# A change to a kernel

A Trainium2 kernel in Tile for eight cores. Each change is traced through the code before it is run; then its result is given, and at the end why.

## The reference

~~~python
import numpy as np
import jax
import jax.numpy as jnp
def _softmax(x, axis=-1):
    return jax.nn.softmax(x, axis=axis)
def _gelu(x):
    return jax.nn.gelu(x, approximate=True)
def _silu(x):
    return jax.nn.silu(x)
def _sigmoid(x):
    return jax.nn.sigmoid(x)
def _layernorm(x, axis=-1, eps=1e-05):
    m = jnp.mean(x, axis=axis, keepdims=True)
    v = jnp.var(x, axis=axis, keepdims=True)
    return (x - m) / jnp.sqrt(v + eps)
def _scatter_add(tgt, idx, src, axis=0):
    return tgt.at[idx].add(src)
def _segment_sum(src, seg, n):
    return jax.ops.segment_sum(src, seg, n)
kernel_name = 'mk_xattn_ffn_d1_seqx_r8_d5d75f'
def setup_float32(seed: int=0):
    np.random.seed(seed)
    _w = jnp.asarray
    def _rec_inputs():
        import jax
        import jax.numpy as jnp
        _rk = jax.random.key(0)
        x = -0.0002928 + 1 * jax.random.normal(jax.random.fold_in(_rk, 1), (8, 56, 128), jnp.float32)
        _lenS = 56 - jax.random.randint(jax.random.fold_in(_rk, 7), (8,), 0, max(1, 56 // 4) + 1, jnp.int32)
        _lenS2 = 1500 - jax.random.randint(jax.random.fold_in(_rk, 8), (8,), 0, max(1, 1500 // 4) + 1, jnp.int32)
        _ctx_1024P = jax.random.normal(jax.random.fold_in(_rk, 11), (8, 16, 128), jnp.float32)
        _ctx_1024c = jax.random.dirichlet(jax.random.fold_in(_rk, 511), 0.3 * jnp.ones((16,), jnp.float32), (8, 1500))
        _ctx_1024t = jnp.einsum('bsk,bkd->bsd', _ctx_1024c, _ctx_1024P)
        _ctx_1024t = _ctx_1024t * jax.lax.rsqrt(jnp.mean(jnp.square(_ctx_1024t)) + 1e-12) * 0.953939
        ctx_1024 = -1.39393e-06 + 0.999914 * (_ctx_1024t + 0.3 * jax.random.normal(jax.random.fold_in(_rk, 611), (8, 1500, 128), jnp.float32))
        return (x, ctx_1024)
    x, ctx_1024 = _rec_inputs()
    def _L0_xattn_setup():
        import jax, jax.numpy as jnp
        import numpy as np
        HEADS = 16
        DIM_HEAD = 64
        QUERY_DIM = 128
        INNER = HEADS * DIM_HEAD
        SCALE = DIM_HEAD ** (-0.5)
        key = jax.random.key(0)
        ks = jax.random.split(key, 6)
        B, N, M = (2, 256, 256)
        x = jax.random.normal(ks[0], (B, N, QUERY_DIM), dtype=jnp.float32)
        context = jax.random.normal(ks[1], (B, M, QUERY_DIM), dtype=jnp.float32)
        s = QUERY_DIM ** (-0.5)
        Wq = jax.random.normal(ks[2], (QUERY_DIM, INNER), dtype=jnp.float32) * s
        Wk = jax.random.normal(ks[3], (QUERY_DIM, INNER), dtype=jnp.float32) * s
        Wv = jax.random.normal(ks[4], (QUERY_DIM, INNER), dtype=jnp.float32) * s
        Wo = jax.random.normal(ks[5], (INNER, QUERY_DIM), dtype=jnp.float32) * INNER ** (-0.5)
        return {'x': x, 'context': context, 'Wq': Wq, 'Wk': Wk, 'Wv': Wv, 'Wo': Wo}
    _L0_xattn_all = _L0_xattn_setup()
    _L0_xattn_in = {k: v for k, v in _L0_xattn_all.items() if k in ('Wq', 'Wk', 'Wv', 'Wo')}
    del _L0_xattn_all
    def _L0_ffn_setup():
        import jax, jax.numpy as jnp
        import numpy as np
        T, Z, D_DIM = (8, 256, 128)
        N_EXP, P_SLOT, H = (64, 32, 128)
        LN_EPS = 1e-05
        key = jax.random.key(0)
        k = jax.random.split(key, 5)
        s = 0.02
        return {'x': jax.random.normal(k[0], (T, Z, D_DIM), dtype=jnp.float32), 'phi_w': jax.random.normal(k[1], (N_EXP * P_SLOT, D_DIM), dtype=jnp.float32) * s, 'phi_b': jax.random.normal(k[2], (N_EXP * P_SLOT,), dtype=jnp.float32) * s, 'expert_w': jax.random.normal(k[3], (N_EXP, D_DIM, H), dtype=jnp.float32) * s, 'expert_b': jax.random.normal(k[4], (N_EXP, H), dtype=jnp.float32) * s}
    _L0_ffn_all = _L0_ffn_setup()
    _L0_ffn_in = {k: v for k, v in _L0_ffn_all.items() if k in ('phi_w', 'phi_b', 'expert_w', 'expert_b')}
    del _L0_ffn_all
    return {'x': x, 'ctx_1024': ctx_1024, 'L0_xattn_Wq': _L0_xattn_in['Wq'], 'L0_xattn_Wk': _L0_xattn_in['Wk'], 'L0_xattn_Wv': _L0_xattn_in['Wv'], 'L0_xattn_Wo': _L0_xattn_in['Wo'], 'L0_ffn_phi_w': _L0_ffn_in['phi_w'], 'L0_ffn_phi_b': _L0_ffn_in['phi_b'], 'L0_ffn_expert_w': _L0_ffn_in['expert_w'], 'L0_ffn_expert_b': _L0_ffn_in['expert_b']}
def reference_float32(x, ctx_1024, L0_xattn_Wq, L0_xattn_Wk, L0_xattn_Wv, L0_xattn_Wo, L0_ffn_phi_w, L0_ffn_phi_b, L0_ffn_expert_w, L0_ffn_expert_b):
    import jax
    import jax.numpy as jnp
    def _L0_xattn_ref(x, context, Wq, Wk, Wv, Wo):
        import jax, jax.numpy as jnp
        import numpy as np
        HEADS = 16
        DIM_HEAD = 64
        QUERY_DIM = 128
        INNER = HEADS * DIM_HEAD
        SCALE = DIM_HEAD ** (-0.5)
        B, N, _ = x.shape
        M = context.shape[1]
        q = (x @ Wq).reshape(B, N, HEADS, DIM_HEAD)
        k = (context @ Wk).reshape(B, M, HEADS, DIM_HEAD)
        v = (context @ Wv).reshape(B, M, HEADS, DIM_HEAD)
        sim = jnp.einsum('bihd,bjhd->bhij', q, k) * SCALE
        attn = jax.nn.softmax(sim, axis=-1)
        out = jnp.einsum('bhij,bjhd->bihd', attn, v)
        out = out.reshape(B, N, INNER)
        return out @ Wo
    def _L0_ffn_ref(x, phi_w, phi_b, expert_w, expert_b):
        import jax, jax.numpy as jnp
        import numpy as np
        T, Z, D_DIM = (8, 256, 128)
        N_EXP, P_SLOT, H = (64, 32, 128)
        LN_EPS = 1e-05
        t, z, d = x.shape
        n = expert_w.shape[0]
        p = phi_w.shape[0] // n
        logits = (jnp.einsum('tzd,ed->tze', x, phi_w) + phi_b).reshape(t, z, n, p)
        D = jax.nn.softmax(logits, axis=3)
        C = jax.nn.softmax(logits, axis=2)
        X_tilde = jnp.einsum('tznp,tzd->npd', D, x)
        X_tilde = jnp.clip(X_tilde, -33000.0, 65000.0)
        mu = jnp.mean(X_tilde, axis=-1, keepdims=True)
        var = jnp.mean(jnp.square(X_tilde - mu), axis=-1, keepdims=True)
        X_tilde = (X_tilde - mu) * jax.lax.rsqrt(var + LN_EPS)
        X_tilde = jnp.tanh(X_tilde)
        Y_tilde = jnp.einsum('npd,ndH->npH', X_tilde, expert_w) + expert_b[:, None, :]
        Y = jnp.einsum('tznp,npH->tzH', C, Y_tilde)
        return Y
    x = x + _L0_xattn_ref(_layernorm(x, axis=-1), ctx_1024, L0_xattn_Wq, L0_xattn_Wk, L0_xattn_Wv, L0_xattn_Wo)
    x = x + _L0_ffn_ref(_layernorm(x, axis=-1), L0_ffn_phi_w, L0_ffn_phi_b, L0_ffn_expert_w, L0_ffn_expert_b)
    return x
_drawn_inputs = setup_float32
def setup_float32(seed=0):
    import zlib
    import numpy as np
    out = dict(_drawn_inputs(seed))
    spreads = {}
    factors = {'L0_ffn_phi_w': 2.776, 'L0_ffn_phi_b': 29.937}
    for name, (base, spread) in spreads.items():
        noise = np.random.default_rng([zlib.crc32(name.encode()), seed]).standard_normal(out[name].shape)
        drawn = base * np.exp(spread * noise) if base else spread * noise
        out[name] = jnp.asarray(drawn.astype(out[name].dtype))
    for name, factor in factors.items():
        out[name] = (out[name] * factor).astype(out[name].dtype)
    return out
def setup_inputs():
    return {k: jnp.asarray(v).astype(jnp.bfloat16) for k, v in setup_float32(0).items()}
def reference(**inputs):
    out = reference_float32(**{k: v.astype(jnp.float32) for k, v in inputs.items()})
    return jax.tree.map(lambda v: v.astype(jnp.bfloat16), out)
~~~

## The kernel

This version passes the check below.

~~~python
import numpy as np
import ml_dtypes
import concourse.bass as bass
from concourse import mybir
AF = mybir.ActivationFunctionType
ALU = mybir.AluOpType
AX = mybir.AxisListType
F32 = mybir.dt.float32
BF = mybir.dt.bfloat16
ET_ = mybir.EngineType
EIGHT = ("core_a", "core_b", "hbm")
G = [list(range(8))]
SAFE_SUM = 1e18
def input_shard_spec():
    return {
        "x": (EIGHT, None, None),
        "ctx_1024": (EIGHT, None, None),
        "L0_ffn_phi_w": (EIGHT, None),
        "L0_ffn_phi_b": (EIGHT,),
        "L0_ffn_expert_w": (EIGHT, None, None),
        "L0_ffn_expert_b": (EIGHT, None),
    }
def consts_array():
    s = np.arange(128)
    sel = (s[:, None] % 32 == s[None, :] % 32) * 1.0
    exp_of = np.zeros((128, 256))
    for n in range(8):
        exp_of[n, 32 * n:32 * n + 32] = 1.0
    sel_n = (s[:, None] // 32 == np.arange(4)[None, :]) * 1.0
    return np.concatenate([sel, exp_of, sel_n], axis=1).astype(ml_dtypes.bfloat16)
def kernel(tc, ins, outs):
    nc = tc.nc
    V, S, P, T = nc.vector, nc.scalar, nc.gpsimd, nc.tensor
    x_d = ins["x"][0]
    ctx_d = ins["ctx_1024"][0].rearrange("(p a) d -> p a d", p=125)
    wq_d, wk_d, wv_d = ins["L0_xattn_Wq"], ins["L0_xattn_Wk"], ins["L0_xattn_Wv"]
    wo_d = ins["L0_xattn_Wo"].rearrange("(j p) d -> p j d", p=128)
    phi_d = ins["L0_ffn_phi_w"].rearrange("(b p) d -> p b d", p=128)
    ew_d = ins["L0_ffn_expert_w"].rearrange("n d h -> d n h")
    table = nc.inline_tensor(consts_array(), "consts_tab")
    out_d = outs[0].rearrange("a p d -> p a d")
    with tc.sbuf_pool(name="cst", bufs=1) as cst, tc.sbuf_pool(name="wk", bufs=1) as wk, \
            tc.sbuf_pool(name="pp", bufs=6) as ppool, \
            tc.psum_pool(name="ps", bufs=2) as ps:
        def ps_s(dt=F32):
            return ps.tile([128, 2, 512 if dt == F32 else 1024], dt, tag="s", name="ps_s")
        def ps_o(dt=F32):
            return ps.tile([128, 512 if dt == F32 else 1024], dt, tag="o", name="ps_o")
        def ps_m(dt=F32):
            return ps.tile([128, 512 if dt == F32 else 1024], dt, tag="m", name="ps_m")
        def mm(out, lhsT, rhs, start=True, stop=True, **kw):
            return T.matmul(out, lhsT=lhsT, rhs=rhs, start=start, stop=stop, **kw)
        x_sb = cst.tile([56, 128], BF, name="x_sb")
        wq = [cst.tile([128, 512], BF, name=f"wq{h}") for h in range(2)]
        wkk = [cst.tile([128, 512], BF, name=f"wk{h}") for h in range(2)]
        ctx = [cst.tile([125, 4, 128], BF, name=f"ctx{c}") for c in range(3)]
        wv = cst.tile([128, 1024], BF, name="wv")
        wo = cst.tile([128, 8, 128], BF, name="wo")
        phi = cst.tile([128, 2, 128], BF, name="phi")
        ew = cst.tile([128, 8, 128], BF, name="ew")
        eb = cst.tile([8, 128], BF, name="eb")
        phib = cst.tile([1, 256], BF, name="phib")
        phib2 = cst.tile([2, 128], BF, name="phib2")
        con = cst.tile([128, 388], BF, name="con")
        sel, exp_of, sel_n = con[:, 0:128], con[0:8, 128:384], con[:, 384:388]
        ones = cst.tile([128, 448], BF, name="ones")
        epsc = cst.tile([128, 1], F32, name="epsc")
        neghalf = cst.tile([128, 1], F32, name="neghalf")
        chk = cst.tile([128, 8], F32, name="chk")
        halves = cst.tile([128, 192], BF, name="halves")
        ident = cst.tile([128, 128], BF, name="ident")
        ph_mine = cst.tile([128, 258], BF, name="ph_mine")
        ph_all = cst.tile([128, 8, 258], BF, name="ph_all")
        xn_all = cst.tile([128, 8, 56], BF, name="xn_all")
        y0_all = cst.tile([128, 8, 128], BF, name="y0_all")
        y1_all = cst.tile([128, 8, 128], BF, name="y1_all")
        ok_all = cst.tile([128, 8, 1], BF, name="ok_all")
        it = cst.tile([1, 1], mybir.dt.int32, name="it")
        o_all = cst.tile([56, 8, 128], BF, name="o_all")
        wkT = [wk.tile([128, 4, 128], BF, name=f"wkT{h}") for h in range(2)]
        qT = [wk.tile([128, 4, 56], BF, name=f"qT{h}") for h in range(2)]
        identf = cst.tile([56, 56], F32, name="identf")
        qp = [wk.tile([128, 2, 224], BF, name=f"qp{h}") for h in range(2)]
        ctxT = [wk.tile([128, 4, 125], BF, name=f"ctxT{c}") for c in range(3)]
        oT = [wk.tile([128, 448], BF, name=f"oT{h}") for h in range(2)]
        at = [wk.tile([128, 224], BF, name=f"at{h}") for h in range(2)]
        def stats(src, tg):
            st = wk.tile([56, 6], F32, name=f"st_{tg}")
            V.bn_stats(st[:], src)
            mv = wk.tile([56, 2], F32, name=f"mv_{tg}")
            V.bn_aggr(mv[:], st[:])
            return mv
        def rstd_rows(mv, tg, dt=F32):
            ln = wk.tile([56, 1], F32, name=f"ln_{tg}")
            S.activation(ln[:], mv[:, 1:2], AF.Ln, bias=epsc[0:56, :])
            rs = wk.tile([56, 1], dt, name=f"rs_{tg}")
            S.activation(rs[:], ln[:], AF.Exp, scale=-0.5)
            return rs
        def wv_mms(pv, h, s):
            for j in range(4):
                col = (8 * h + 2 * j + s) * 64
                mm(pv[64 * s:64 * s + 64, 56 * j:56 * j + 56], wv[:, col:col + 64], oT[h][:, 224 * s + 56 * j:224 * s + 56 * j + 56])
        def wo_mms(py, h):
            if h == 0:
                mm(py[0:56, 0:128], ident[0:56, 0:56], x_sb[:], True, False)
            for j in range(4):
                mm(py[0:56, 0:128], at[h][:, 56 * j:56 * j + 56], wo[:, 4 * h + j, :], False, h == 1 and j == 3)
        def moe(cc, sems, safe, finish_attention, get_py, check_sums=None):
            tg = "s" if safe else "f"
            def tile(shape, dt, name):
                return wk.tile(shape, dt, name=f"{name}_{tg}")
            def warm(n, cols=448):
                for i in range(0 if safe else n):
                    mm(spare[0][:, 0, 0:cols], ident[:], ones[:, 0:cols])
            def bias_e(b):
                mm(pl[b][0:112, :].rearrange("p (i q n) -> p i q n", i=4, n=4), ones[0:1, 0:112],
                   phib[:, 128 * b:128 * b + 128].rearrange("o (n q) -> o q n", n=4).unsqueeze(1).to_broadcast([1, 4, 32, 4]), True, False)
            spare = [ps_s()]
            pl = [ps_o(), ps_o()]
            finish_attention()
            py = get_py()
            bias_e(0)
            bias_e(1)
            pe = ps_s()
            def bias_c(i):
                mm(pe[:, i, 0:448].rearrange("p (a t) -> p a t", a=8), ident[:],
                   ph_all[:, 4 * i:4 * i + 4, 256:258].unsqueeze(3).to_broadcast([128, 4, 2, 56]), True, False)
            bias_c(0)
            bias_c(1)
            x1 = tile([56, 128], F32, "x1")
            mv = stats(py[0:56, 0:128], "b" + tg)
            rs1 = rstd_rows(mv, "b" + tg, BF)
            S.preload_act_table_set("exp_and_others")
            xc1 = tile([56, 128], BF, "xc1")
            V.tensor_scalar(out=xc1[:], in0=py[0:56, 0:128], scalar1=mv[:, 0:1], scalar2=None, op0=ALU.subtract)
            pt = ps_m(BF)
            T.transpose(pt[:, 0:56], xc1[:], ident[0:56, 0:56])
            mm(spare[0][:, 1, 0:56], rs1[:, 0:1].to_broadcast([56, 128]), ident[0:56, 0:56])
            warm(2)
            xcT = tile([128, 56], BF, "xcT")
            V.tensor_copy(xcT[:], pt[:, 0:56])
            xn_mine = tile([128, 56], BF, "xn_mine")
            V.tensor_tensor(out=xn_mine[:], in0=xcT[:], in1=spare[0][:, 1, 0:56], op=ALU.mult)
            V.tensor_copy(x1[:], py[0:56, 0:128])
            inc = cc.remote_dma_broadcast_einops(xn_all[:], xn_mine[:], remote_sem=sems[0], repeat="R p f -> S p R f")
            cc.wait_inc(sems[0], inc, acquire=[xn_all[:]])
            xf = xn_all[:].rearrange("p r t -> p (r t)")
            if not safe:
                check_sums(0)
                check_sums(1)
            for a in range(16):
                mm(pe[:, a // 8, 56 * (a % 8):56 * (a % 8) + 56], ph_all[:, a // 2, 128 * (a % 2):128 * (a % 2) + 128], xn_mine[:],
                   False, a % 8 == 7)
            CU = tile([128, 16, 56], BF, "CU")
            if safe:
                Lc = tile([128, 16, 56], F32, "Lc")
                V.tensor_copy(Lc[:].rearrange("p (i a) t -> p i (a t)", i=2), pe[:, :, 0:448])
                mxc = tile([128, 56], BF, "mxc")
                V.tensor_reduce(out=mxc[:], in_=Lc[:].rearrange("p a t -> p t a"), axis=AX.X, op=ALU.max)
                pm = ps_m(BF)
                T.transpose(pm[0:56, 0:128], mxc[:], ident[:])
                mg = tile([56, 32], BF, "mg")
                V.tensor_reduce(out=mg[:], in_=pm[0:56, 0:128].rearrange("t (g p) -> t p g", g=4), axis=AX.X, op=ALU.max)
                mg4 = tile([56, 4, 32], BF, "mg4")
                V.tensor_copy(mg4[:], mg[:].unsqueeze(1).to_broadcast([56, 4, 32]))
                pm = ps_m(BF)
                T.transpose(pm[:, 0:56], mg4[:].rearrange("t g p -> t (g p)"), ident[0:56, 0:56])
                V.tensor_tensor(out=Lc[:], in0=Lc[:], in1=pm[:, 0:56].unsqueeze(1).to_broadcast([128, 16, 56]), op=ALU.subtract)
                S.activation(CU[:], Lc[:], AF.Exp)
            else:
                for i in range(2):
                    S.activation(CU[:, 8 * i:8 * i + 8, :].rearrange("p a t -> p (a t)"), pe[:, i, 0:448], AF.Exp)
                sT = ps_s()
                for b in range(2):
                    mm(sT[:, b, 0:448], ident[:], ph_mine[:, 256 + b:257 + b].to_broadcast([128, 448]), True, False)
            E = tile([112, 2, 4, 128], BF, "E")
            ET = tile([128, 2, 448], BF, "ET")
            rD = tile([112, 2, 16], BF, "rD")
            Dw = tile([112, 2, 4, 128], BF, "Dw")
            xtok = tile([112, 4, 128], BF, "xtok")
            def e_mms(b):
                for i in range(4):
                    mm(pl[b][0:112, 128 * i:128 * i + 128], xf[:, 112 * i:112 * i + 112],
                       ph_mine[:, 128 * b:128 * b + 128].rearrange("p (n q) -> p q n", n=4), False, i == 3)
            def x_transposes():
                px = ps_m(BF)
                for i in range(4):
                    T.transpose(px[0:112, 128 * i:128 * i + 128], xf[:, 112 * i:112 * i + 112], ident[:])
                V.tensor_copy(xtok[:], px[0:112, 0:512].rearrange("p (i d) -> p i d", i=4))
            def d_inv(b, src):
                with nc.allow_low_precision(reason="softmax weights feed a bf16 matmul"):
                    V.reciprocal(rD[:, b, :], src)
            def d_mul(b):
                V.tensor_tensor(out=Dw[:, b].rearrange("p i (q n) -> p i q n", n=4), in0=E[:, b].rearrange("p i (q n) -> p i q n", n=4),
                                in1=rD[:, b, :].rearrange("p (i n) -> p i n", n=4).unsqueeze(2).to_broadcast([112, 4, 32, 4]), op=ALU.mult)
            if safe:
                for b in range(2):
                    e_mms(b)
                x_transposes()
                Le = tile([112, 8, 32, 4], F32, "Le")
                for b in range(2):
                    V.tensor_copy(Le[:, 4 * b:4 * b + 4].rearrange("p i q n -> p (i q n)"), pl[b][0:112, :])
                mxe = tile([112, 8, 4], F32, "mxe")
                V.tensor_reduce(out=mxe[:], in_=Le[:].rearrange("p i q n -> p i n q"), axis=AX.X, op=ALU.max)
                V.tensor_tensor(out=Le[:], in0=Le[:], in1=mxe[:].unsqueeze(2).to_broadcast([112, 8, 32, 4]), op=ALU.subtract)
                S.activation(E[:].rearrange("p b i e -> p (b i e)"), Le[:].rearrange("p i q n -> p (i q n)"), AF.Exp)
                Ds = tile([112, 8, 4], F32, "Ds")
                V.tensor_reduce(out=Ds[:], in_=E[:].rearrange("p b i (q n) -> p (b i) n q", n=4), axis=AX.X, op=ALU.add)
            else:
                for b in range(2):
                    mm(sT[:, b, 0:448], ph_mine[:, 128 * b:128 * b + 128], xf, False, True)
                e_mms(0)
                x_transposes()
                e_mms(1)
                for b in range(2):
                    S.activation(ET[:, b, :], sT[:, b, 0:448], AF.Exp)
                    S.activation(E[:, b].rearrange("p i e -> p (i e)"), pl[b][0:112, :], AF.Exp)
                pd = ps_s()
                spare[0] = pd
                def d_sums(b):
                    for i in range(4):
                        mm(pd[0:112, 1, 16 * b + 4 * i:16 * b + 4 * i + 4], ET[:, b, 112 * i:112 * i + 112], sel_n)
                d_sums(0)
                d_sums(1)
            X = [tile([128, 128], F32, f"X{b}") for b in range(2)]
            st = [tile([128, 6], F32, f"stx{b}") for b in range(2)]
            mv = [tile([128, 2], F32, f"mvx{b}") for b in range(2)]
            ve = [tile([128, 1], F32, f"vex{b}") for b in range(2)]
            rsx = [tile([128, 1], F32, f"rsx{b}") for b in range(2)]
            Xc = [tile([128, 128], BF, f"Xc{b}") for b in range(2)]
            Tt = [tile([128, 128], BF, f"Tt{b}") for b in range(2)]
            TT = [tile([128, 128], BF, f"TT{b}") for b in range(2)]
            y_mine = [tile([128, 128], BF, f"ym{b}") for b in range(2)]
            y_all = [y0_all, y1_all]
            rZ = tile([128, 56], F32, "rZ")
            pX = [None, None]
            def x_mms(b):
                pX[b] = ps_o()
                for i in range(4):
                    mm(pX[b][:, 0:128], Dw[:, b, i, :], xtok[:, i, :], i == 0, i == 3)
            def clip(b):
                V.tensor_scalar(out=X[b][:], in0=pX[b][:, 0:128], scalar1=-33000.0, scalar2=65000.0, op0=ALU.max, op1=ALU.min)
            def rs_pow(b):
                V.tensor_scalar(out=ve[b][:], in0=mv[b][:, 1:2], scalar1=1e-5, scalar2=None, op0=ALU.add)
                P.tensor_tensor(out=rsx[b][:], in0=ve[b][:], in1=neghalf[:], op=ALU.pow)
            def center(b):
                V.tensor_scalar(out=Xc[b][:], in0=X[b][:], scalar1=mv[b][:, 0:1], scalar2=None, op0=ALU.subtract)
            for b in range(2):
                d_inv(b, Ds[:, 4 * b:4 * b + 4].rearrange("p i n -> p (i n)") if safe else pd[0:112, 1, 16 * b:16 * b + 16])
                d_mul(b)
                x_mms(b)
                warm(2)
            clip(0)
            V.bn_stats(st[0][:], X[0][:])
            V.bn_aggr(mv[0][:], st[0][:])
            rs_pow(0)
            pY = ps_s()
            for b in range(2):
                mm(pY[:, b, 0:128], exp_of[:, 128 * b:128 * b + 128], eb[:], True, False)
            clip(1)
            center(0)
            pZ = ps_m()
            for a in range(16):
                mm(pZ[:, 0:56], sel, CU[:, a, :], a == 0, a == 15)
            V.bn_stats(st[1][:], X[1][:])
            V.bn_aggr(mv[1][:], st[1][:])
            rs_pow(1)
            center(1)
            warm(1)
            pT = [ps_m(BF), None]
            S.activation(Tt[0][:], Xc[0][:], AF.Tanh, scale=rsx[0][:])
            T.transpose(pT[0][:, 0:128], Tt[0][:], ident[:])
            warm(2)
            V.tensor_copy(TT[0][:], pT[0][:, 0:128])
            V.reciprocal(rZ[:], pZ[:, 0:56])
            def checks():
                ok = tile([128, 8], F32, "ok")
                V.tensor_scalar(out=ok[:, 0:4], in0=chk[:, 0:4], scalar1=SAFE_SUM, scalar2=None, op0=ALU.is_le)
                V.tensor_scalar(out=ok[:, 4:8], in0=chk[:, 4:8], scalar1=1.0 / SAFE_SUM, scalar2=None, op0=ALU.is_ge)
                ok1 = tile([128, 1], BF, "ok1")
                V.tensor_reduce(out=ok1[:], in_=ok[:], axis=AX.X, op=ALU.min)
                return ok1
            def experts(b):
                for n in range(4 * b, 4 * b + 4):
                    mm(pY[32 * (n % 4):32 * (n % 4) + 32, b, 0:128], TT[b][:].rearrange("p (q n) -> p q n", n=4)[:, :, n % 4], ew[:, n, :],
                       False, True, tile_position=(0, 32 * (n % 4)))
                S.activation(y_mine[b][:], pY[:, b, 0:128], AF.Copy)
                inc = cc.remote_dma_broadcast_einops(y_all[b][:], y_mine[b][:], remote_sem=sems[1 + b], repeat="R p f -> S p R f")
                cc.wait_inc(sems[1 + b], inc, acquire=[y_all[b][:]])
            if not safe:
                V.tensor_reduce(out=chk[0:112, 2:3], in_=rD[:].rearrange("p b n -> p (b n)"), axis=AX.X, op=ALU.max)
                V.tensor_reduce(out=chk[0:112, 4:5], in_=rD[:].rearrange("p b n -> p (b n)"), axis=AX.X, op=ALU.min)
                V.tensor_reduce(out=chk[:, 3:4], in_=rZ[:], axis=AX.X, op=ALU.max)
                V.tensor_reduce(out=chk[:, 7:8], in_=rZ[:], axis=AX.X, op=ALU.min)
            S.activation(Tt[1][:], Xc[1][:], AF.Tanh, scale=rsx[1][:])
            experts(0)
            warm(1)
            pT[1] = ps_m(BF)
            T.transpose(pT[1][:, 0:128], Tt[1][:], ident[:])
            V.tensor_copy(TT[1][:], pT[1][:, 0:128])
            if not safe:
                ok1 = checks()
                inc = cc.remote_dma_broadcast_einops(ok_all[:], ok1[:], remote_sem=sems[5], repeat="R p f -> S p R f")
                cc.wait_inc(sems[5], inc, acquire=[ok_all[:]])
            experts(1)
            warm(2)
            CT = tile([128, 16, 56], BF, "CT")
            for b in range(2):
                V.tensor_tensor(out=CT[:, b::2, :], in0=CU[:, b::2, :], in1=rZ[:].unsqueeze(1).to_broadcast([128, 8, 56]), op=ALU.mult)
            pR = ps_m()
            mm(pR[0:56, 0:128], identf[:], x1[:], True, False)
            for b in range(2):
                for r in range(8):
                    mm(pR[0:56, 0:128], CT[:, 2 * r + b, :], y_all[b][:, r, :], False, b == 1 and r == 7)
                if b == 0 and not safe:
                    pok = ps_m()
                    mm(pok[0:1, 0:8], ones[:, 0:1], ok_all[:, :, 0])
                    tot = cst.tile([1, 1], F32, name="tot")
                    V.tensor_reduce(out=tot[:], in_=pok[0:1, 0:8], axis=AX.X, op=ALU.add)
                    V.tensor_scalar(out=it[:], in0=tot[:], scalar1=1023.5, scalar2=None, op0=ALU.is_lt)
            o_mine = tile([56, 128], BF, "o_mine")
            V.tensor_copy(o_mine[:], pR[0:56, 0:128])
            inc = cc.remote_dma_broadcast_einops(o_all[:], o_mine[:], remote_sem=sems[3], repeat="R p f -> S p R f")
            cc.wait_inc(sems[3], inc, acquire=[o_all[:]])
        with tc.manual_schedule(engines={ET_.PE, ET_.Activation, ET_.DVE, ET_.Pool, ET_.SP}):
            D = nc.sync.dma_start
            D(out=x_sb[:], in_=x_d)
            D(out=wkk[0][:], in_=wk_d[:, 0:512])
            D(out=wq[0][:], in_=wq_d[:, 0:512])
            D(out=ctx[0][:], in_=ctx_d[:, 0:4, :])
            D(out=wkk[1][:], in_=wk_d[:, 512:1024])
            D(out=wq[1][:], in_=wq_d[:, 512:1024])
            D(out=ctx[1][:], in_=ctx_d[:, 4:8, :])
            D(out=ctx[2][:], in_=ctx_d[:, 8:12, :])
            D(out=phi[:], in_=phi_d)
            D(out=phib2[:], in_=ins["L0_ffn_phi_b"].rearrange("(b p) -> b p", b=2))
            D(out=wv[:], in_=wv_d[:, :])
            D(out=wo[:], in_=wo_d)
            D(out=con[:], in_=table[:, :])
            D(out=phib[:], in_=ins["L0_ffn_phi_b"][None, :])
            D(out=eb[:], in_=ins["L0_ffn_expert_b"][:, :])
            D(out=ew[:], in_=ew_d)
            S.preload_act_table_set("natural_log_exp_and_others")
            V.memset(ones[:], 1.0)
            V.memset(epsc[:], 1e-5)
            V.memset(halves[:], 0.0)
            V.memset(halves[:, 64:128], 1.0)
            V.memset(neghalf[:], -0.5)
            V.memset(chk[:], 1.0)
            P.memset(ident[:], 1.0)
            P.affine_select(out=ident[:], in_=ident[:], compare_op=ALU.is_equal, fill=0.0, base=0, pattern=[[-1, 128]], channel_multiplier=1)
            P.tensor_copy(identf[:], ident[0:56, 0:56])
            junk = ps_s()
            def warm(n, cols=448):
                for i in range(n):
                    mm(junk[:, 0, 0:cols], ones[:, 0:128], ones[:, 0:cols])
            warm(5)
            warm(1, 128)
            mv = stats(x_sb[:], "a")
            c0 = wk.tile([56, 128], BF, name="c0")
            rs = rstd_rows(mv, "a")
            xc0 = wk.tile([56, 128], BF, name="xc0")
            V.tensor_scalar(out=xc0[:], in0=x_sb[:], scalar1=mv[:, 0:1], scalar2=None, op0=ALU.subtract)
            V.tensor_scalar(out=c0[:], in0=xc0[:], scalar1=rs[:], scalar2=None, op0=ALU.mult)
            with tc.collective(replica_groups=G, shared_outs=[xn_all[:], ph_all[:], y0_all[:], y1_all[:], o_all[:], ok_all[:]], sems=6) as cc:
                cT = wk.tile([128, 56], BF, name="cT")
                def wk_tr(h, j, dst, k):
                    T.transpose(dst[:, 128 * k:128 * k + 128], wkk[h][:, 128 * j:128 * j + 128], ident[:])
                def wk_evac(eng, h, lo, hi, src):
                    s_ = src[:, 0:128 * (hi - lo)].rearrange("p (j d) -> p j d", j=hi - lo)
                    if eng is S:
                        S.activation(wkT[h][:, lo:hi, :], s_, AF.Copy)
                    else:
                        V.tensor_copy(wkT[h][:, lo:hi, :], s_)
                def q_mms(h, pq):
                    for j in range(4):
                        mm(pq[:, 56 * j:56 * j + 56], wq[h][:, 128 * j:128 * j + 128], cT[:])
                def q_evac(eng, h, lo, hi, pq):
                    s_ = pq[:, 56 * lo:56 * hi].rearrange("p (j t) -> p j t", j=hi - lo)
                    if eng is S:
                        S.activation(qT[h][:, lo:hi, :], s_, AF.Copy, scale=0.125)
                    else:
                        V.tensor_scalar(out=qT[h][:, lo:hi, :], in0=s_, scalar1=0.125, scalar2=None, op0=ALU.mult)
                def qp_mms(h, s, dst):
                    for j in range(4):
                        mm(dst[:, 56 * j:56 * j + 56], wkT[h][64 * s:64 * s + 64, j, :], qT[h][64 * s:64 * s + 64, j, :])
                def ctx_transposes(c, dst):
                    for a in range(4):
                        T.transpose(dst[:, 128 * a:128 * a + 125], ctx[c][:, a, :], ident[0:125, 0:125])
                def ctx_evac(eng, c, src):
                    s_ = src[:, 0:512].rearrange("p (a k) -> p a k", a=4)[:, :, 0:125]
                    if eng is S:
                        S.activation(ctxT[c][:], s_, AF.Copy)
                    else:
                        V.tensor_copy(ctxT[c][:], s_)
                pk0 = ps_m(BF)
                for j in range(4):
                    wk_tr(0, j, pk0, j)
                warm(2, 128)
                pt = ps_o(BF)
                T.transpose(pt[:, 0:56], c0[:], ident[0:56, 0:56])
                V.tensor_copy(cT[:], pt[:, 0:56])
                warm(1, 256)
                wk_evac(S, 0, 0, 4, pk0)
                pc = ps_s(BF)
                pqa, pqb = ps_o(), ps_o()
                for j in range(4):
                    dst = pqa if j < 2 else pqb
                    mm(dst[:, 56 * (j % 2):56 * (j % 2) + 56], wq[0][:, 128 * j:128 * j + 128], cT[:])
                V.tensor_scalar(out=qT[0][:, 0:2, :], in0=pqa[:, 0:112].rearrange("p (j t) -> p j t", j=2), scalar1=0.125, scalar2=None, op0=ALU.mult)
                S.activation(qT[0][:, 2:4, :], pqb[:, 0:112].rearrange("p (j t) -> p j t", j=2), AF.Copy, scale=0.125)
                ctx_transposes(0, pc[:, 0, :])
                ctx_evac(V, 0, pc[:, 0, :])
                pqp = [ps_o(), ps_o()]
                qp_mms(0, 0, pqp[0])
                qp_mms(0, 1, pqp[1])
                S.activation(qp[0][:, 0, :], pqp[0][:, 0:224], AF.Copy)
                V.tensor_copy(qp[0][:, 1, :], pqp[1][:, 0:224])
                pk1 = ps_m(BF)
                for j in range(4):
                    wk_tr(1, j, pk1, j)
                wk_evac(S, 1, 0, 4, pk1)
                pc1 = ps_m(BF)
                ctx_transposes(1, pc1)
                ctx_evac(V, 1, pc1)
                NG = 12
                pst, pex, po, acc, rS, pv, pS = {}, {}, {}, {}, {}, {}, {}
                def st_mms(g):
                    h, q = divmod(g, 6)
                    pst[g] = ps_s()
                    for b in range(2):
                        a = 2 * q + b
                        mm(pst[g][0:125, b, 0:448], ctxT[a // 4][:, a % 4, :], qp[h][:].rearrange("p s r -> p (s r)"))
                def exps(g):
                    pex[g] = ppool.tile([125, 2, 448], BF, tag="p", name="p")
                    if g == NG - 1:
                        for s in range(2):
                            S.activation(pex[g][:, :, 224 * s:224 * s + 224], pst[g][0:125, :, 224 * s:224 * s + 224], AF.Exp)
                    elif g == 0:
                        for b in range(2):
                            S.activation(pex[g][:, b, :], pst[g][0:125, b, 0:448], AF.Exp)
                    else:
                        S.activation(pex[g][:], pst[g][0:125, :, 0:448], AF.Exp)
                def pv_mms(g):
                    h, q = divmod(g, 6)
                    if q == 0:
                        po[h] = [ps_o()] if h == 0 else [ps_o(), ps_o()]
                    n = 448 // len(po[h])
                    for s, dst in enumerate(po[h]):
                        for b in range(2):
                            a = 2 * q + b
                            mm(dst[:, 0:n], ctx[a // 4][:, a % 4, :], pex[g][:, b, n * s:n * s + n], start=(a == 0), stop=(a == 11))
                def fold(h, dst, src):
                    V.tensor_tensor(out=dst[:], in0=src[:, 0, :], in1=src[:, 1, :], op=ALU.add)
                def add_up(g):
                    h, q = divmod(g, 6)
                    if q == 1:
                        acc[h] = wk.tile([125, 2, 448], BF, name=f"acc{h}")
                        V.tensor_tensor(out=acc[h][:], in0=pex[g - 1][:], in1=pex[g][:], op=ALU.add)
                    elif q > 1 and g < NG - 2:
                        V.tensor_tensor(out=acc[h][:], in0=acc[h][:], in1=pex[g][:], op=ALU.add)
                    if g in (5, 9):
                        a2 = wk.tile([125, 448], BF, name=f"accs{h}")
                        fold(h, a2, acc[h])
                        acc[h] = a2
                    if g == 10:
                        t = wk.tile([125, 448], BF, name="fold10")
                        fold(h, t, pex[g])
                        acc[2] = t
                    if g == 11:
                        acc[3] = wk.tile([125, 448], BF, name="fold11")
                        for s in range(2):
                            c = slice(224 * s, 224 * s + 224)
                            V.tensor_tensor(out=acc[3][:, c], in0=pex[g][:, 0, c], in1=pex[g][:, 1, c], op=ALU.add)
                def sum_mm(h, s, src, first, last):
                    mm(pS[h][:, 0:224], halves[0:125, 64 - 64 * s:192 - 64 * s], src[:, 224 * s:224 * s + 224], start=first, stop=last)
                def ln_sums(h):
                    lnS = wk.tile([128, 224], F32, name=f"lnS{h}")
                    S.activation(lnS[:], pS[h][:, 0:224], AF.Ln)
                    rS[h] = lnS
                def inv_sums(h):
                    r = wk.tile([128, 224], F32, name=f"rS{h}")
                    S.activation(r[:], rS[h][:], AF.Exp, scale=-1.0)
                    rS[h] = r
                def at_evac(h, lo=0, hi=224):
                    V.tensor_tensor(out=at[h][:, lo:hi], in0=pv[h][:, lo:hi], in1=rS[h][:, lo:hi], op=ALU.mult)
                def check_sums(h):
                    V.tensor_reduce(out=chk[:, h:h + 1], in_=rS[h][:], axis=AX.X, op=ALU.max)
                    V.tensor_reduce(out=chk[:, 5 + h:6 + h], in_=rS[h][:], axis=AX.X, op=ALU.min)
                st_mms(0)
                st_mms(1)
                pq1 = ps_m()
                q_mms(1, pq1)
                q_evac(V, 1, 0, 4, pq1)
                pp2 = ps_o(BF)
                for b in range(2):
                    T.transpose(pp2[:, 128 * b:128 * b + 128], phi[:, b, :], ident[:])
                T.transpose(pp2[:, 256:258], phib2[:], ident[0:2, 0:2])
                pc2 = ps_m(BF)
                ctx_transposes(2, pc2)
                V.tensor_copy(ph_mine[:], pp2[:, 0:258])
                ctx_evac(V, 2, pc2)
                inc = cc.remote_dma_broadcast_einops(ph_all[:], ph_mine[:], remote_sem=cc.sems[4], repeat="R p f -> S p R f")
                cc.wait_inc(cc.sems[4], inc, acquire=[ph_all[:]])
                pqp1 = [ps_m(), ps_o()]
                qp_mms(1, 0, pqp1[0])
                qp_mms(1, 1, pqp1[1])
                for s in range(2):
                    V.tensor_copy(qp[1][:, s, :], pqp1[s][:, 0:224])
                for g in range(NG):
                    exps(g)
                    if g + 2 < NG:
                        st_mms(g + 2)
                    if g < NG - 1:
                        pv_mms(g)
                    if g != 5:
                        add_up(g)
                    if g == 5:
                        V.tensor_copy(oT[0][:], po[0][0][:, 0:448])
                        add_up(g)
                    if g == 7:
                        pS[0] = ps_m()
                        for s in range(2):
                            sum_mm(0, s, acc[0], s == 0, s == 1)
                    if g == 10:
                        pS[1] = ps_m()
                        pv[1] = ps_s()[:, 0, :]
                g = NG - 1
                for s in range(2):
                    sum_mm(1, s, acc[1], s == 0, False)
                ln_sums(0)
                inv_sums(0)
                for s in range(2):
                    for b in range(2):
                        a = 10 + b
                        mm(po[1][s][:, 0:224], ctx[a // 4][:, a % 4, :], pex[g][:, b, 224 * s:224 * s + 224], start=False, stop=(a == 11))
                    V.tensor_copy(oT[1][:, 224 * s:224 * s + 224], po[1][s][:, 0:224])
                    if s == 0:
                        for s2 in range(2):
                            sum_mm(1, s2, acc[2], False, False)
                for s in range(2):
                    sum_mm(1, s, acc[3], False, s == 1)
                ln_sums(1)
                rS1 = wk.tile([128, 224], F32, name="rS1")
                for lo in (0, 112):
                    S.activation(rS1[:, lo:lo + 112], rS[1][:, lo:lo + 112], AF.Exp, scale=-1.0)
                rS[1] = rS1
                pv[0] = ps_m()
                wv_mms(pv[0], 0, 0)
                wv_mms(pv[0], 0, 1)
                at_evac(0)
                wv_mms(pv[1], 1, 0)
                wv_mms(pv[1], 1, 1)
                py = ps_m()
                wo_mms(py, 0)
                def finish_attention():
                    at_evac(1, 0, 112)
                    at_evac(1, 112, 224)
                    wo_mms(py, 1)
                moe(cc, cc.sems, False, finish_attention, lambda: py, check_sums)
            D(out=out_d, in_=o_all[:])
        bad = nc.values_load(it[0:1, 0:1], min_val=0, max_val=1)
        with tc.If(bad > 0, preferred_fallthrough_block=False):
            for h in range(2):
                qf = qp[h][:].rearrange("p s r -> p (s r)")
                for k in range(4):
                    sa, sb = ps_s(), ps_o()
                    parts = [sa[0:112, 0, 0:500], sa[0:112, 1, 0:500], sb[0:112, 0:500]]
                    mx = wk.tile([112, 3], F32, name=f"mx{h}{k}")
                    for c in range(3):
                        mm(parts[c], qf[:, 112 * k:112 * k + 112], ctxT[c][:].rearrange("p a k -> p (a k)"))
                        V.tensor_reduce(out=mx[:, c:c + 1], in_=parts[c], axis=AX.X, op=ALU.max)
                    nm = wk.tile([112, 1], F32, name=f"nm{h}{k}")
                    V.tensor_reduce(out=nm[:], in_=mx[:], axis=AX.X, op=ALU.max)
                    V.tensor_scalar(out=nm[:], in0=nm[:], scalar1=-1.0, scalar2=None, op0=ALU.mult)
                    pe = wk.tile([112, 3, 500], F32, name="pexp")
                    for c in range(3):
                        S.activation(pe[:, c, :], parts[c], AF.Exp, bias=nm[:])
                    sm = wk.tile([112, 1], F32, name=f"sm{h}{k}")
                    V.tensor_reduce(out=sm[:], in_=pe[:].rearrange("p c k -> p (c k)"), axis=AX.X, op=ALU.add)
                    V.reciprocal(sm[:], sm[:])
                    pb = wk.tile([112, 12, 125], BF, name="pexpb")
                    V.tensor_scalar(out=pb[:].rearrange("p a k -> p (a k)"), in0=pe[:].rearrange("p c k -> p (c k)"), scalar1=sm[:], scalar2=None, op0=ALU.mult)
                    pacc = ps_o()
                    for a in range(12):
                        pt = ps_m(BF)
                        T.transpose(pt[0:125, 0:112], pb[:, a, :], ident[0:112, 0:112])
                        pTs = ppool.tile([125, 112], BF, tag="pt", name="pTs")
                        V.tensor_copy(pTs[:], pt[0:125, 0:112])
                        mm(pacc[:, 0:112], ctx[a // 4][:, a % 4, :], pTs[:], a == 0, a == 11)
                    V.tensor_copy(oT[h][:, 112 * k:112 * k + 112], pacc[:, 0:112])
                pvs = ps_m()
                for s in range(2):
                    wv_mms(pvs, h, s)
                V.tensor_copy(at[h][:], pvs[:, 0:224])
            pys = ps_m()
            for h in range(2):
                wo_mms(pys, h)
            with tc.collective(replica_groups=G, shared_outs=[xn_all[:], y0_all[:], y1_all[:], o_all[:]], sems=4) as cc:
                moe(cc, cc.sems, True, lambda: None, lambda: pys)
            nc.sync.dma_start(out=out_d, in_=o_all[:])
~~~

## The check

Each version is built for the chip and then run in the instruction-level simulator with its race detector on. The run must end, and the outputs must be finite and agree with the reference within bounds. A version can fail by a data race, a semaphore race, a deadlock, NaN or inf, wrong values, a read of memory that it has not written, or a refusal by the build. The simulator fills memory that was never written with NaN and refuses most reads of bytes that still belong to an earlier tile. Tile gives a tile its slot at its first write; tiles of one tag take their slots in the order in which the code first writes them, while other ready work may be reordered; a deadlock over slots is found when the kernel is built.

## Change 1, to the kernel above

~~~diff
--- before.py
+++ after.py
@@ -58,11 +58,11 @@
         wo = cst.tile([128, 8, 128], BF, name="wo")
         phi = cst.tile([128, 2, 128], BF, name="phi")
         ew = cst.tile([128, 8, 128], BF, name="ew")
-        eb = cst.tile([8, 128], BF, name="eb")
-        phib = cst.tile([1, 256], BF, name="phib")
+        eb = cst.tile([128, 128], BF, name="eb")
+        phib = cst.tile([128, 256], BF, name="phib")
         phib2 = cst.tile([2, 128], BF, name="phib2")
         con = cst.tile([128, 388], BF, name="con")
-        sel, exp_of, sel_n = con[:, 0:128], con[0:8, 128:384], con[:, 384:388]
+        sel, exp_of, sel_n = con[:, 0:128], con[:, 128:384], con[:, 384:388]
         ones = cst.tile([128, 448], BF, name="ones")
         epsc = cst.tile([128, 1], F32, name="epsc")
         neghalf = cst.tile([128, 1], F32, name="neghalf")
@@ -113,8 +113,8 @@
                 for i in range(0 if safe else n):
                     mm(spare[0][:, 0, 0:cols], ident[:], ones[:, 0:cols])
             def bias_e(b):
-                mm(pl[b][0:112, :].rearrange("p (i q n) -> p i q n", i=4, n=4), ones[0:1, 0:112],
-                   phib[:, 128 * b:128 * b + 128].rearrange("o (n q) -> o q n", n=4).unsqueeze(1).to_broadcast([1, 4, 32, 4]), True, False)
+                mm(pl[b][0:112, :].rearrange("p (i q n) -> p i q n", i=4, n=4), ident[:, 0:1].to_broadcast([128, 112]),
+                   phib[:, 128 * b:128 * b + 128].rearrange("o (n q) -> o q n", n=4).unsqueeze(1).to_broadcast([128, 4, 32, 4]), True, False)
             spare = [ps_s()]
             pl = [ps_o(), ps_o()]
             finish_attention()
@@ -136,7 +136,6 @@
             pt = ps_m(BF)
             T.transpose(pt[:, 0:56], xc1[:], ident[0:56, 0:56])
             mm(spare[0][:, 1, 0:56], rs1[:, 0:1].to_broadcast([56, 128]), ident[0:56, 0:56])
-            warm(2)
             xcT = tile([128, 56], BF, "xcT")
             V.tensor_copy(xcT[:], pt[:, 0:56])
             xn_mine = tile([128, 56], BF, "xn_mine")
@@ -216,12 +215,10 @@
                     S.activation(ET[:, b, :], sT[:, b, 0:448], AF.Exp)
                     S.activation(E[:, b].rearrange("p i e -> p (i e)"), pl[b][0:112, :], AF.Exp)
                 pd = ps_s()
-                spare[0] = pd
+                spare[0] = ps_s()
                 def d_sums(b):
                     for i in range(4):
                         mm(pd[0:112, 1, 16 * b + 4 * i:16 * b + 4 * i + 4], ET[:, b, 112 * i:112 * i + 112], sel_n)
-                d_sums(0)
-                d_sums(1)
             X = [tile([128, 128], F32, f"X{b}") for b in range(2)]
             st = [tile([128, 6], F32, f"stx{b}") for b in range(2)]
             mv = [tile([128, 2], F32, f"mvx{b}") for b in range(2)]
@@ -246,10 +243,13 @@
             def center(b):
                 V.tensor_scalar(out=Xc[b][:], in0=X[b][:], scalar1=mv[b][:, 0:1], scalar2=None, op0=ALU.subtract)
             for b in range(2):
+                if not safe:
+                    d_sums(b)
                 d_inv(b, Ds[:, 4 * b:4 * b + 4].rearrange("p i n -> p (i n)") if safe else pd[0:112, 1, 16 * b:16 * b + 16])
                 d_mul(b)
+            for b in range(2):
                 x_mms(b)
-                warm(2)
+                warm(1)
             clip(0)
             V.bn_stats(st[0][:], X[0][:])
             V.bn_aggr(mv[0][:], st[0][:])
@@ -323,6 +323,8 @@
             inc = cc.remote_dma_broadcast_einops(o_all[:], o_mine[:], remote_sem=sems[3], repeat="R p f -> S p R f")
             cc.wait_inc(sems[3], inc, acquire=[o_all[:]])
         with tc.manual_schedule(engines={ET_.PE, ET_.Activation, ET_.DVE, ET_.Pool, ET_.SP}):
+            P.memset(phib[:], 0.0)
+            P.memset(eb[:], 0.0)
             D = nc.sync.dma_start
             D(out=x_sb[:], in_=x_d)
             D(out=wkk[0][:], in_=wk_d[:, 0:512])
@@ -337,8 +339,8 @@
             D(out=wv[:], in_=wv_d[:, :])
             D(out=wo[:], in_=wo_d)
             D(out=con[:], in_=table[:, :])
-            D(out=phib[:], in_=ins["L0_ffn_phi_b"][None, :])
-            D(out=eb[:], in_=ins["L0_ffn_expert_b"][:, :])
+            D(out=phib[0:1, :], in_=ins["L0_ffn_phi_b"][None, :])
+            D(out=eb[0:8, :], in_=ins["L0_ffn_expert_b"][:, :])
             D(out=ew[:], in_=ew_d)
             S.preload_act_table_set("natural_log_exp_and_others")
             V.memset(ones[:], 1.0)
~~~

### Trace

1. Hunks in order.
 - `eb` becomes [128, 128] and `phib` [128, 256]; `exp_of` becomes `con[:, 128:384]`, all 128 rows.
 - `bias_e`: stationary operand `ident[:, 0:1].to_broadcast([128, 112])`, moving operand 128 partitions of `phib`, into the two `pl` tiles (tag "o").
 - `warm(2)` after the `rs1` broadcast matmul is removed.
 - `spare[0] = pd` becomes `spare[0] = ps_s()`, one more tile of tag "s" (two slots, two banks each). The two `d_sums` calls leave this place.
 - The D loop is split: `d_sums(b)`, `d_inv(b)`, `d_mul(b)` for both b, then `x_mms(b)` with `warm(1)`.
 - Two Pool memsets of `phib` and `eb` come first in the schedule; two DMAs now write rows 0:1 and 0:8 only.

2. Values of `bias_e`. `ident` is built by `P.memset(ident[:], 1.0)` and `affine_select` with `is_equal`, so column 0 is 1 at partition 0 and 0 elsewhere. `lhsT.T @ rhs` gives, for every m of 112, 1·phib[0, ·] + 0·phib[1..127, ·]. Could a zero meet a NaN in rows 1..127? `P.memset(phib[:], 0.0)` writes all 128 rows, so the products are 0·0. The result equals the old `ones[0:1, 0:112]` product.

3. Shapes of `bias_e`. `phib[:, 128b:128b+128]` is [128, 128]; the rearrange gives [128, 32, 4], unsqueeze and broadcast [128, 4, 32, 4], that is 512 columns, one fp32 bank. Only the partition count changed. The step-0 stationary operand stays along the free dimension, with partitions from dim 0, and both operands span K=128. Output rows 0:112 and the start flag are as before, so the later `e_mms` accumulation sees the same bits set. `ident` is written long before, and Tile orders Pool's write against the PE read.

4. Values of `eb` and `exp_of`. `consts_array` fills `exp_of[n, ...]` for n in 0..7 of a zeros((128, 256)); rows 8..127 are zero. The DMA `D(out=con[:], in_=table[:, :])` fills all of `con`. `P.memset(eb[:], 0.0)` fills rows 8..127 of `eb`. For b=0 column m in 0..31 picks row 0; for b=1 columns 96..127 pick row 7. Same sums as with K=8.

5. Order of memset against DMA. Could the zero land after the bias? The memset precedes the DMA in the code, and the two tiles overlap on row 0 (rows 0..7 for `eb`), a write-after-write dependency that Tile turns into a semaphore wait on the sync queue. The memsets are the first work on Pool and depend on nothing, so the SP queue cannot stall for ever there. PE reads depend on both writers. Nothing is left unordered.

6. Removed `warm(2)`. It wrote bank 0 of the first spare tile, which nobody read. `xn_mine` reads bank 1, `spare[0][:, 1, 0:56]`, still written by the `rs1` matmul. No wait that other work relies on goes with it; the tile's first write was already the `rs1` matmul.

7. Tag "s" slots, fast path, in order of first write: `pe` (by `bias_c(0)`), the first spare A (by the `rs1` matmul), `sT`, `pd`, the new spare N (by `warm(1)` after `x_mms(0)`), `pY`. Two slots.
 - `sT` and `pd` take the slots of `pe` and A. A ends with the DVE multiply into `xn_mine`; `pe` ends with the two CU exps, which precede the ET exps on ScalarE.
 - N needs a third place: does one exist at that point? `sT` ends with `S.activation(ET[:, b, :], sT[:, b, 0:448], AF.Exp)` for b=1. `d_sums(1)` already reads that ET, so that exp precedes N in any case.
 - `pY` needs the slot of `pd`, since N lives until the final `warm(2)`. `pd` is last read by `d_inv(1)`.

8. Does `d_inv(1)` lie behind `pY` somewhere, closing a cycle? DVE order is `d_inv(0)`, `d_mul(0)`, `d_inv(1)`, `d_mul(1)`, `clip(0)`. PE order is `d_sums(0)`, `d_sums(1)`, `x_mms(0)`, warm, `x_mms(1)`, warm, the `pY` bias matmuls. `d_inv(1)` needs only `d_sums(1)`. No DVE item before it needs `x_mms` or `pY`. In the old order `pd` was spare and lived to the end while `pY` took the slot of `sT`; the count of live tiles is still two. After `pY` the fast path takes no further "s" tile, so N's long life blocks nothing. Had warms still written `pd`, `pY` would have had no slot, but `spare[0]` now names N.

9. Bank conflict on `pd`. Both halves sit in bank 1: columns 0..15 for b=0, 16..31 for b=1. DVE now reads 0..15 in `d_inv(0)` while `d_sums(1)` follows on PE. The Trainium skill's PSUM page says that a TensorE write and a VectorE read of one bank and quadrant collide even on disjoint columns. Is the pair ordered? Tile tracks banks within a tile and serializes two engines on one bank, so `d_sums(1)` waits for `d_inv(0)`, which needs only `d_sums(0)`: no cycle, and no overlap.

10. Do the start flags of `d_sums(1)` spoil the first half? By that page `first_mm` clears bits and not data, and each of the eight matmuls is a complete group. Columns 0..15 also have been read already.

11. `x_mms` after the split. `x_mms(0)` writes `pX[0]` in the "o" slot of `pl[0]`, and `x_mms(1)` that of `pl[1]`; both ended with the E exps. `Dw[:, b]` is written by `d_mul(b)` and `xtok` by `x_transposes`, both earlier. `warm(1)` writes N bank 0, which nobody reads.

12. Safe path. `warm` does nothing there, `d_sums` is guarded by `if not safe`, and `d_inv` takes `Ds`. `phib`, `eb` and `con` stay in pool "cst". Its "s" tiles are unchanged.

13. Space: `eb` and `phib` keep their bytes per partition, 256 and 512, and a tile of few partitions already reserved them on all 128. Collective semaphores are untouched.

14. Weighing. The riskiest new access is `d_sums(1)` writing bank 1 of `pd` beside the DVE read of `d_inv(0)`; Tile's bank-level ordering inside one tile closes it. Next is N's slot, closed by the ET exps and by `pd` ending at `d_inv(1)`. No fault was found; the forecast is a pass.

Verdict before the run: it passes the check (chance of passing: 91 in 100).

### Result

The version passed the check.

## Why change 1 passed

A near version gave wrong values:

~~~text
AssertionError: relative error 6.854925e-02 > 2e-2
assert 0.06854924994815731 < 0.02
~~~

From that version to this one:

~~~diff
--- before.py
+++ after.py
@@ -247,9 +247,9 @@
                     d_sums(b)
                 d_inv(b, Ds[:, 4 * b:4 * b + 4].rearrange("p i n -> p (i n)") if safe else pd[0:112, 1, 16 * b:16 * b + 16])
-                if b == 1:
-                    clip(0)
                 d_mul(b)
+            for b in range(2):
                 x_mms(b)
-                warm(2)
+                warm(1)
+            clip(0)
             V.bn_stats(st[0][:], X[0][:])
             V.bn_aggr(mv[0][:], st[0][:])
@@ -324,4 +324,6 @@
             cc.wait_inc(sems[3], inc, acquire=[o_all[:]])
         with tc.manual_schedule(engines={ET_.PE, ET_.Activation, ET_.DVE, ET_.Pool, ET_.SP}):
+            P.memset(phib[:], 0.0)
+            P.memset(eb[:], 0.0)
             D = nc.sync.dma_start
             D(out=x_sb[:], in_=x_d)
@@ -351,6 +353,4 @@
             P.affine_select(out=ident[:], in_=ident[:], compare_op=ALU.is_equal, fill=0.0, base=0, pattern=[[-1, 128]], channel_multiplier=1)
             P.tensor_copy(identf[:], ident[0:56, 0:56])
-            P.memset(phib[:], 0.0)
-            P.memset(eb[:], 0.0)
             junk = ps_s()
             def warm(n, cols=448):
~~~

The easiest place to break was the padding of `phib` and `eb` to 128 rows. Each tile now has two writers of the same bytes: a Pool memset of all rows and a DMA into `phib[0:1, :]` or `eb[0:8, :]`. Tile orders overlapping writes by their order in the code, so the one written last in the code decides the value. In the passing version `P.memset(phib[:], 0.0)` and `P.memset(eb[:], 0.0)` stand before `D = nc.sync.dma_start`. The DMAs therefore land on the zeros: the bias rows hold data, and the rest hold 0.

In the near version the same memsets stood after `P.tensor_copy(identf[:], ident[0:56, 0:56])`, below the DMAs. Ordered after them, they cleared rows that had just been loaded. `bias_e` then added 0 to the logits in `pl`, and the `exp_of` matmul added 0 in place of the expert bias. `ph_mine` kept its own bias, through `phib2`, so E and its denominators from `ET` disagreed. That is finite, ordered and wrong, which fits `relative error 6.854925e-02 > 2e-2` with no race reported. The share of each bias is not run. The moved `clip(0)` followed `x_mms(0)` in both versions, so it changes no value. The rule comes from the code and Tile's write-after-write tracking.

On a chip. No chip run of this version is shown, and a pass in the simulator leaves that open.

The trace in hindsight. Step 5 decided it: it asked whether the zero could land after the bias, and closed that with the memset preceding the DMA in the code. Steps 2 and 4 supply the other half: rows 1..127 of `phib` and 8..127 of `eb` meet only zero weights, so they need to be written and finite, which the memset makes them. One aside in step 8 is false: had the warms still written `pd`, the new spare would never have been written and would have held no slot, and `pY` would have taken the slot of `sT`, as in the old order. The conclusion of step 8 does not rest on that aside. Step 14 ranked `d_sums(1)` beside `d_inv(0)` as the riskiest access, while the near run shows the memset order as the place that broke. The pass settles, for the simulator, the doubts on the slots of tag "s" and on bank 1 of `pd`. Step 9's ordering rests on Tile's bank tracking, not on a printed wait.

To carry over. When a partly loaded tile is padded by a memset of all its rows, check that the memset stands before the DMA in the code: Tile orders the two writes as written, and a later memset erases the data without any race.
